# A change to a kernel

A Trainium2 kernel in raw Bass. Each change is traced through the code before it is run; then its result is given, and at the end why.

## The inputs

From the reference program:

~~~python
kernel_name = 'mk_decoder_preln_d2_seqx_r4_87e854'
~~~

The reference program's inputs, by name, type and shape:

~~~text
x: float32 [16, 256, 256]
ctx_1024: float32 [16, 256, 256]
fside_BxSxS2_0: float32 [16, 256, 256]
mask_BxS2_if1: int32 [16, 256]
L0_attn_q: float32 [256]
L0_attn_k: float32 [256]
L0_attn_log_decay: float32 [16]
L0_attn_norm_weight: float32 [256]
L0_attn_o_w: float32 [256, 256]
L0_xattn_Wq: float32 [256, 256]
L0_xattn_bq: float32 [256]
L0_xattn_Wk: float32 [256, 256]
L0_xattn_bk: float32 [256]
L0_xattn_Wv: float32 [256, 256]
L0_xattn_bv: float32 [256]
L0_xattn_Wo: float32 [256, 256]
L0_xattn_bo: float32 [256]
L0_ffn_gate_w: float32 [8, 256]
L0_ffn_w1: float32 [8, 256, 1024]
L0_ffn_b1: float32 [8, 1024]
L0_ffn_w2: float32 [8, 1024, 256]
L0_ffn_b2: float32 [8, 256]
L1_attn_ln1_g: float32 [256]
L1_attn_ln1_b: float32 [256]
L1_attn_ln2_g: float32 [256]
L1_attn_ln2_b: float32 [256]
L1_attn_time_decay: float32 [256]
L1_attn_time_first: float32 [256]
L1_attn_time_mix_k: float32 [256]
L1_attn_time_mix_v: float32 [256]
L1_attn_time_mix_r: float32 [256]
L1_attn_att_Wk: float32 [256, 256]
L1_attn_att_Wv: float32 [256, 256]
L1_attn_att_Wr: float32 [256, 256]
L1_attn_att_Wo: float32 [256, 256]
L1_attn_cm_k: float32 [256]
L1_attn_cm_r: float32 [256]
L1_attn_ffn_Wk: float32 [1024, 256]
L1_attn_ffn_Wr: float32 [256, 256]
L1_attn_ffn_Wv: float32 [256, 1024]
L1_xattn_Wq: float32 [256, 256]
L1_xattn_bq: float32 [256]
L1_xattn_Wk: float32 [256, 256]
L1_xattn_bk: float32 [256]
L1_xattn_Wv: float32 [256, 256]
L1_xattn_bv: float32 [256]
L1_xattn_Wo: float32 [256, 256]
L1_xattn_bo: float32 [256]
L1_xattn_lambda_bias: float32 []
L1_ffn_weight: float32 [256, 256]
L1_ffn_bias: float32 [256]
~~~

## The kernel

This version passes the check below. Parts that the changes do not touch are left out, as marked.

~~~python
from contextlib import ExitStack
import concourse.bass as bass
from concourse import mybir
F32 = mybir.dt.float32
BF16 = mybir.dt.bfloat16
F16 = mybir.dt.float16
FP8 = mybir.dt.float8e4
I32 = mybir.dt.int32
U32 = mybir.dt.uint32
ALU = mybir.AluOpType
ACT = mybir.ActivationFunctionType
AX = mybir.AxisListType
# ... lines 13 to 20 left out
DC = D // P
# ... lines 22 to 25 left out
HEAD = 1
class Chain:
    def __init__(self, eng, sem):
        self.eng, self.sem, self.n = eng, sem, 0
    def done(self, ins):
        self.n += 1
        return ins.then_inc(self.sem, 1)
    def wait(self):
        self.eng.wait_ge(self.sem, self.n)
    def close(self):
        self.wait()
        self.eng.sem_clear(self.sem)
        self.n = 0
def wait_alone(eng, stood, *waits):
    for sem, n in waits:
        eng.wait_ge(sem, n + HEAD)
    eng.sem_inc(stood, 1)
# ... lines 43 to 59 left out
def layer_norm_stats(dve, chain, src, stats, aggr, measured):
    for t in range(TB):
        chain.done(dve.bn_stats(stats[:, t, :], src(t)))
    chain.wait()
    for t in range(TB):
        last = dve.bn_aggr(aggr[:, t, :], stats[:, t, :])
    last.then_inc(measured, 1)
def inverse_root(pool, out, in_, scale, add, minus_half, summed, ready, turn, stood):
    pool.tensor_scalar(out, in_, scale, add, ALU.mult, ALU.add).then_inc(summed, 1)
    wait_alone(pool, stood, (summed, turn + 1))
    pool.tensor_tensor(out, out, minus_half, ALU.pow).then_inc(ready, 1)
def layer_norm_apply(dve, src, out, aggr, rstd, normed):
    for t in range(TB):
        last = dve.tensor_scalar(out(t), src(t), aggr[:, t, 0:1], rstd[:, t:t + 1], ALU.subtract, ALU.mult)
# ... lines 74 to 79 left out
    after = 1 if ahead == 1 else 3
# ... lines 81 to 88 left out
def has_next(b, ahead=1):
    return not isinstance(b, int) or b + ahead < B
# ... lines 91 to 125 left out
def decay_attention(nc, ins, X, x):
    with Phase(nc, "dec") as ph:
# ... lines 128 to 163 left out
        stood_p = ph.own("stood_p")
# ... lines 165 to 181 left out
        def _(pool):
# ... lines 183 to 193 left out
            def norm_root(n):
                wait_alone(pool, stood_p, (measured, n + 1))
                inverse_root(pool, rstd[:, :], aggr[:, :, 1], 1.0, LN_EPS, minus_half[:, :], var_eps, rstd_ready, n, stood_p)
# ... lines 197 to 199 left out
            for b, h, s in turns(pool, ahead=3):
                wait_alone(pool, stood_p, (sum_sq_ready, b + 1))
                inverse_root(pool, rms[:, :], sum_sq[:, :], 1.0 / D, 1e-6, minus_half[:, :], mean_eps, rms_ready, b, stood_p)
# ... lines 203 to 278 left out
        def _(dve):
            dve.wait_ge(loaded, 16 * n_loads)
            dve.tensor_tensor(qk[:, :], q_col[:, :], k_col[:, :], ALU.mult).then_inc(qk_ready, 1)
# ... lines 282 to 284 left out
            chain.wait()
# ... lines 286 to 294 left out
            def scan(n, s):
                dve.wait_ge(v_ready, n + 1 + HEAD)
                for c in range(DC):
                    last = dve.tensor_tensor_scan(o[:, s, c, :], lam[:, c:c + 1].broadcast_to([P, S]),
                                                  v[:, s, c, :], 0.0, ALU.mult, ALU.add)
# ... lines 300 to 309 left out
            for b, h, s in turns(dve, ahead=3):
# ... lines 311 to 319 left out
                for t in range(TB):
                    last = dve.scalar_tensor_tensor(tile_of(X, b, t), p_y[s][:, t * D:(t + 1) * D], rms[:, t:t + 1],
                                                    tile_of(X, b, t), ALU.mult, ALU.add)
# ... lines 323 to 325 left out
PAIRS = H // 2
UNITS = TB * PAIRS
# ... lines 328 to 331 left out
def cross_attention(nc, ins, X, layer, causal):
    low = causal
    DT = BF16 if low else F32
    name = f"L{layer}_xattn_"
    with Phase(nc, f"xa{layer}") as ph:
        ident = ph.sb("ident", [P, P], F32)
        ident_d = ph.sb("ident_d", [P, P], DT) if low else ident
# ... lines 339 to 341 left out
        cols_d = ph.sb("cols_d", [P, 2, DC])
        rows = ph.sb("rows", [P, 2, D])
        rows_d = ph.sb("rows_d", [P, 2, D], DT) if low else rows
        side = ph.sb("side", [P, 2, 4])
        parity = ph.sb("parity", [P, 2])
# ... lines 347 to 353 left out
        ctx_d = ph.sb("ctx_d", [P, TB, D], DT) if low else None
# ... lines 355 to 360 left out
        q_r = ph.sb("q_r", [P, DC, S], DT) if low else None
        q_f = ph.sb("q_f", [P, DC, S], DT) if low else None
        k_r = ph.sb("k_r", [P, DC, S], DT) if low else None
        v_r = ph.sb("v_r", [P, TB, D], DT) if low else None
        v_f = ph.sb("v_f", [P, TB, D], DT) if low else None
# ... lines 366 to 376 left out
        y_r = ph.sb("y_r", [P, TB, D], DT) if low else None
        y_f = ph.sb("y_f", [P, TB, D], DT if low else F32)
        p_a = [ph.ps(f"p_a{i}") for i in range(2)]
        p_ad = [a[:, :].bitcast(BF16)[:, 0:512] if low else a for a in p_a]
# ... lines 381 to 383 left out
        names = ("loaded_w loaded_c ident_ready turned freed consts cast ones_set "
                 "measured var_eps rstd_ready normed turned_x x_ready c_ready k_proj k_read q_proj q_read v_proj v_read "
                 "q_ready k_ready v_ready off_ready neg_ready scored shifted exped p_turned p_copied_a p_copied_v pv sums_read sums_turned "
                 "o_ready turned_o oT_ready y_ready y_read y_biased added chain_v chain_a chain_p stood_v stood_p").split()
        (loaded_w, loaded_c, ident_ready, turned, freed, consts, cast, ones_set,
         measured, var_eps, rstd_ready, normed, turned_x, x_ready, c_ready, k_proj, k_read, q_proj, q_read, v_proj, v_read,
         q_ready, k_ready, v_ready, off_ready, neg_ready, scored, shifted, exped, p_turned, p_copied_a, p_copied_v, pv, sums_read, sums_turned,
         o_ready, turned_o, oT_ready, y_ready, y_read, y_biased, added, chain_v, chain_a, chain_p, stood_v, stood_p) = (
            ph.own(n) if n.startswith(OWN) else ph.sem(n) for n in names)
        if not low:
            k_read, q_read, v_read, y_read = k_ready, q_ready, v_ready, y_biased
# ... lines 395 to 397 left out
        TURN, SUM = 2, 4
        AT_NORM, AT_X, AT_O, AT_K, AT_Y, AT_Q, AT_V = 1, 4, 7, 8, 9, 11, 13
        def keys(t):
            return (t + 1) * P if causal else S
        def live(b, m):
            return m >= 0 or not at(b, 0)
        def at(b, n):
            return isinstance(b, int) and b == n
        def has_before(b):
            return not at(b, 0)
        def tile_done(b, n):
            if n % PAIRS or not live(b, n - 1) or (at(b, B) and n > 0):
                return None
            return TB * b + n // PAIRS
        def has_next(b):
            return not isinstance(b, int) or b < B - 1
        @block.sync
        def _(sp):
            def load(b, h, s):
                sp.dma_start(ctx[:, s, :, :], ins["ctx_1024"][bass.ds(b, 1), :, :].rearrange("a (t p) d -> p (a t) d", p=P)).then_inc(ctx_in[s], 16)
                if causal:
                    sp.dma_start(raw[:, s, :], ins["mask_BxS2_if1"][bass.ds(b, 1), :].rearrange("a k -> (a k)").partition_broadcast(P)).then_inc(raw_in[s], 16)
                else:
                    sp.dma_start(raw[:, s, :, :], ins["fside_BxSxS2_0"][bass.ds(b, 1), :, :].rearrange("a (t p) k -> p (a t) k", p=P)).then_inc(raw_in[s], 16)
            load(0, 0, 0)
            for n, m in enumerate(("Wq", "Wk", "Wv", "Wo")):
                sp.dma_start(w_nat[:, n, :, :], ins[name + m].rearrange("(c p) d -> p c d", p=P)).then_inc(loaded_w, 16)
            with nc.allow_non_contiguous_dma(reason="vectors of 256 numbers"):
                for n, m in enumerate(("bq", "bk")):
                    sp.dma_start(cols[:, n, :], columns(ins[name + m])).then_inc(loaded_c, 16)
                for n, m in enumerate(("bv", "bo")):
                    sp.dma_start(rows[:, n, :], ins[name + m].partition_broadcast(P)).then_inc(loaded_c, 16)
                if not causal:
                    sp.dma_start(lam_b[:, :], ins["L1_xattn_lambda_bias"].partition_broadcast(P)).then_inc(loaded_c, 16)
            for b, h, s in turns(sp):
                if has_next(b):
                    if has_before(b):
                        sp.wait_ge(cast if low else turned_x, b + HEAD)
                        sp.wait_ge(neg_ready, b + HEAD)
                    load(b + 1, h + s, 1 - s)
        n_cols = 4 if causal else 5
        @block.gpsimd
        def _(pool):
            make_identity(pool, ident[:, :], ident_ready)
            chain = Chain(pool, chain_p)
            pool.wait_ge(ident_ready, 2 + HEAD)
            if low:
                chain.done(pool.tensor_copy(ident_d[:, :], ident[:, :]))
            chain.done(pool.memset(minus_half[:, :], -0.5))
            chain.done(pool.memset(v[:, :, :, :, :], 1.0))
            chain.done(pool.memset(side[:, :, :], -1.0 / DH ** 0.5))
            chain.wait()
            for n in range(2):
                chain.done(pool.affine_select(out=side[:, n, :], in_=side[:, n, :], compare_op=ALU.is_ge, fill=0.0,
                                              base=-DH * n, pattern=[[-2 * DH, 4]], channel_multiplier=1))
            chain.wait()
            for n in range(2):
                chain.done(pool.affine_select(out=side[:, n, :], in_=side[:, n, :], compare_op=ALU.is_ge, fill=0.0,
                                              base=DH * n + DH - 1, pattern=[[2 * DH, 4]], channel_multiplier=-1))
            chain.wait()
            pool.sem_inc(ones_set, 1)
            def prepare(b, h, s):
                if low:
                    pool.wait_ge(ctx_in[s], 16 * h + 16)
                    wait_alone(pool, stood_p, (turned_x, b))
                    pool.tensor_copy(ctx_d[:, :, :], ctx[:, s, :, :]).then_inc(cast, 1)
                wait_alone(pool, stood_p, (measured, b + 1))
                inverse_root(pool, rstd[:, :], aggr[:, :, 1], 1.0, LN_EPS, minus_half[:, :], var_eps, rstd_ready, b, stood_p)
                pool.wait_ge(raw_in[s], 16 * h + 16)
                if not isinstance(b, int) or b >= 2:
                    pool.wait_ge(shifted, UNITS * (b - 1) + HEAD)
                pool.sem_inc(stood_p, 1)
                if causal:
                    pool.tensor_scalar(key_off[:, s, :], raw[:, s, :], 0.0, OFF, ALU.is_le, ALU.mult).then_inc(off_ready, 1)
                    wait_alone(pool, stood_p, (off_ready, b + 1))
                    for t in range(TB):
                        last = pool.affine_select(out=neg[:, s, t, :], in_=key_off[:, s, :], compare_op=ALU.is_ge,
                                                  fill=OFF, base=t * P, pattern=[[-1, S]], channel_multiplier=1)
                    last.then_inc(neg_ready, 1)
                else:
# ... lines 478 to 495 stand in the diff
                    wait_alone(pool, stood_p, (pv, UNITS * (b - 1)))
                for t in range(TB):
                    chain.done(pool.tensor_tensor(v_f[:, t, :], v_r[:, t, :], rows_d[:, 0, :], ALU.add))
                chain.wait()
                pool.tensor_copy(v[:, s, :, :, 0:DH], v_f[:, :, :].rearrange("p t (h r) -> p t h r", r=DH)).then_inc(v_ready, 1)
            def add(b):
                wait_alone(pool, stood_p, (y_biased, b + 1))
                pool.tensor_tensor(X[:, bass.ds(TB * b, TB), :], y_f[:, :, :], X[:, bass.ds(TB * b, TB), :], ALU.add).then_inc(added, 1)
# ... lines 504 to 510 stand in the diff
                if has_next(b):
                    prepare(b + 1, h + s, 1 - s)
# ... lines 513 to 519 stand in the diff
            return (p_copied_a, (m + 1) // 2) if m % 2 else (p_copied_v, m // 2 + 1)
        @block.tensor
        def _(pe):
            def turn(bank, tiles, done):
                for c in range(DC):
                    for t in range(TB):
                        last = pe.transpose(bank[:, c * S + t * P:c * S + (t + 1) * P], tiles(t)[:, c * P:(c + 1) * P], ident_d[:, :])
                if done is not None:
                    last.then_inc(done, 1)
            def project(bank, n, src, done):
                for oc in range(DC):
                    for ic in range(DC):
                        last = pe.matmul(bank[:, oc * S:(oc + 1) * S], w[:, n, ic, oc * P:(oc + 1) * P],
                                         src[:, ic, :], start=(ic == 0), stop=(ic == DC - 1))
                last.then_inc(done, 1)
            def project_rows(bank, src, n, done):
                for t in range(TB):
                    for ic in range(DC):
                        last = pe.matmul(bank[:, t * D:(t + 1) * D], src[:, ic, t * P:(t + 1) * P], w[:, n, ic, :],
                                         start=(ic == 0), stop=(ic == DC - 1))
                last.then_inc(done, 1)
            def turn_inputs(b, h, s):
                pe.wait_ge(normed, b + 1 + HEAD)
                if low:
                    pe.wait_ge(cast, b + 1 + HEAD)
                else:
                    pe.wait_ge(ctx_in[s], 16 * h + 16)
                if not at(b, 0):
                    pe.wait_ge(v_read, b + HEAD)
                    pe.wait_ge(q_read, b + HEAD)
                turn(p_ad[0], lambda t: xn[:, t, :], None)
                turn(p_ad[1], lambda t: ctx_d[:, t, :] if low else ctx[:, s, t, :], turned_x)
            def project_keys(b):
                pe.wait_ge(c_ready, b + 1 + HEAD)
                project(p_a[1], 1, cT, k_proj)
            def project_queries(b):
                pe.wait_ge(x_ready, b + 1 + HEAD)
                pe.wait_ge(k_read, b + 1 + HEAD)
                project(p_a[1], 0, xT, q_proj)
            def project_values(b):
                if not at(b, 0) and not at(b, 1):
                    pe.wait_ge(y_read, b - 1 + HEAD)
                project_rows(p_a[0], cT, 2, v_proj)
            def scores(b, s, n):
                t, j = divmod(n, PAIRS)
                if n == 0:
                    pe.wait_ge(q_ready, b + 1 + HEAD)
                    pe.wait_ge(k_ready, b + 1 + HEAD)
                if live(b, n - 2):
                    pe.wait_ge(shifted, UNITS * b + n - 1 + HEAD)
                for e in range(2):
                    h = 2 * j + e
                    c, r = h // 8, 32 * (h % 8 // 2)
                    last = pe.matmul(p_s[n % 2][:, e * S:e * S + keys(t)], q[r:r + 32, s, e, c, t * P:(t + 1) * P],
                                     k[r:r + 32, s, c, 0:keys(t)], start=True, stop=True)
                last.then_inc(scored, 1)
            def turn_unit(b, m):
                t = m % UNITS // PAIRS
                pe.wait_ge(exped, UNITS * b + m + 1 + HEAD)
                if live(b, m - 2):
                    former, count = copied(m - 2)
                    pe.wait_ge(former, UNITS // 2 * b + count + HEAD)
                for e in range(2):
                    for kt in range(keys(t) // P):
                        last = pe.transpose(p_p[m % 2][:, (e * TB + kt) * P:(e * TB + kt + 1) * P],
                                            pr[:, m % RB, e, kt * P:(kt + 1) * P], ident[:, :])
                last.then_inc(p_turned, 1)
            def sum_unit(b, s, m):
                t, j = divmod(m % UNITS, PAIRS)
                nk = keys(t) // P
                own, count = copied(m)
                pe.wait_ge(own, UNITS // 2 * b + count + HEAD)
                if j == 0:
                    if t == 0:
                        pe.wait_ge(v_ready, b + 1 + HEAD)
                    if not at(b, 0):
                        pe.wait_ge(o_ready, TB * (b - 1) + t + 1 + HEAD)
                for e in range(2):
                    h = 2 * j + e
                    for kt in range(nk):
# ... lines 600 to 609 left out
            if not low:
# ... lines 611 to 613 left out
            pe.wait_ge(freed, (1 if low else 4) + HEAD)
# ... lines 615 to 619 left out
            for b, h, s in turns(pe, drain=True):
                for n in range(UNITS):
                    if at(b, B) and n > AT_Y:
                        break
                    if not at(b, B):
                        scores(b, s, n)
                    if live(b, n - TURN) and (not at(b, B) or n < TURN):
                        turn_unit(b, n - TURN)
                    if live(b, n - SUM) and (not at(b, B) or n < SUM):
                        sum_unit(b, s if n >= SUM else 1 - s, n - SUM)
                    done = tile_done(b, n - SUM - 1)
                    if done is not None:
                        turn_sums((n - SUM - 2) % UNITS // PAIRS, done)
# ... lines 633 to 644 left out
                    if n == AT_Q and has_next(b):
# ... lines 646 to 648 left out
        def turned_unit(m):
            nk = keys(m % UNITS // PAIRS) // P
            return prT[:, m % RB, :, 0:nk, :], p_p[m % 2][:, :].rearrange("p (e k q) -> p e k q", e=2, k=TB)[:, :, 0:nk, :]
        @block.scalar
        def _(act):
            def read_x(b):
                act.wait_ge(turned_x, b + 1 + HEAD)
                if not at(b, 0):
                    act.wait_ge(q_proj, b + HEAD)
                act.activation(flat(xT[:, :, :]), p_ad[0][:, :], ACT.Copy).then_inc(x_ready, 1)
            def read_keys(b):
                act.wait_ge(k_proj, b + 1 + HEAD)
                if not at(b, 0):
                    act.wait_ge(k_ready, b + HEAD)
                act.activation(flat(k_r[:, :, :]), p_a[1][:, :], ACT.Copy).then_inc(k_read, 1)
            def read_queries(b, s):
                act.wait_ge(q_proj, b + 1 + HEAD)
                if low:
                    if not at(b, 0):
                        act.wait_ge(q_ready, b + HEAD)
                    act.activation(flat(q_r[:, :, :]), p_a[1][:, :], ACT.Copy).then_inc(q_read, 1)
                else:
                    if not at(b, 0):
                        act.wait_ge(scored, UNITS * (b - 1) + HEAD)
                    for e in range(2):
                        for c in range(DC):
                            last = act.activation(q[:, s, e, c, :], p_a[1][:, c * S:(c + 1) * S], ACT.Identity,
                                                  bias=q_bias[:, c, e:e + 1], scale=parity[:, e:e + 1])
                    last.then_inc(q_ready, 1)
            def read_values(b):
                act.wait_ge(v_proj, b + 1 + HEAD)
                if not at(b, 0):
                    act.wait_ge(v_ready, b + HEAD)
                act.activation(flat(v_r[:, :, :]), p_a[0][:, :], ACT.Copy).then_inc(v_read, 1)
            act.wait_ge(loaded_w, 64)
            if low:
                act.activation(w[:, :, :, :], w_nat[:, :, :, :], ACT.Copy).then_inc(freed, 1)
            else:
                evacuate_blocks(act, [flat(w[:, n, :, :]) for n in range(4)], p_a, turned, freed)
            act.wait_ge(consts, 1 + HEAD)
            read_x(0)
            if low:
                read_keys(0)
            read_queries(0, 0)
            if low:
                read_values(0)
            for b, h, s in turns(act, drain=True):
                for n in range(UNITS):
                    if at(b, B) and n > AT_Y:
                        break
                    if not at(b, B):
                        t = n // PAIRS
                        act.wait_ge(shifted, UNITS * b + n + 1 + HEAD)
                        if live(b, n - RB):
                            act.wait_ge(p_turned, UNITS * b + n - RB + 1 + HEAD)
                        for e in range(2):
                            last = act.activation(pr[:, n % RB, e, 0:keys(t)], sc[:, n % RB, e, 0:keys(t)], ACT.Exp,
                                                  bias=nmax[:, n % RB, e:e + 1], scale=-1.0)
                        last.then_inc(exped, 1)
                    m = n - TURN
                    if m % 2 == 1 and live(b, m) and (not at(b, B) or n < TURN):
                        act.wait_ge(p_turned, UNITS * b + m + 1 + HEAD)
                        if live(b, m - RB):
                            act.wait_ge(pv, UNITS * b + m - RB + 1 + HEAD)
                        act.activation(*turned_unit(m), ACT.Copy).then_inc(p_copied_a, 1)
                    done = tile_done(b, n - SUM)
                    if done is not None:
                        act.wait_ge(pv, UNITS * b + n - SUM + HEAD)
                        if not (at(b, 0)):
                            act.wait_ge(sums_turned, done - 1 + HEAD)
                        act.activation(flat(sums[:, :, :]), p_o[(n - SUM - 1) % UNITS // PAIRS][:, :], ACT.Copy).then_inc(sums_read, 1)
                    if n == AT_X and has_next(b):
                        read_x(b + 1)
                    if n == AT_O and has_before(b):
                        act.wait_ge(turned_o, b + HEAD)
                        if not at(b, 1):
                            act.wait_ge(y_ready, b - 1 + HEAD)
                        act.activation(flat(oT[:, :, :]), p_ad[0][:, :], ACT.Copy).then_inc(oT_ready, 1)
                    if n == AT_K and has_next(b) and low:
                        read_keys(b + 1)
                    if n == AT_Y and has_before(b) and low:
                        act.wait_ge(y_ready, b + HEAD)
                        if not at(b, 1):
                            act.wait_ge(y_biased, b - 1 + HEAD)
                        act.activation(flat(y_r[:, :, :]), p_a[0][:, :], ACT.Copy).then_inc(y_read, 1)
                    if n == AT_Q and has_next(b):
                        read_queries(b + 1, 1 - s)
                    if n == AT_V and has_next(b) and low:
                        read_values(b + 1)
        @block.vector
        def _(dve):
            chain = Chain(dve, chain_v)
            def measure(b):
                layer_norm_stats(dve, chain, lambda t: tile_of(X, b, t), stats, aggr, measured)
            def norm(b):
                dve.wait_ge(rstd_ready, b + 1 + HEAD)
                if not at(b, 0):
                    dve.wait_ge(turned_x, b + HEAD)
                layer_norm_apply(dve, lambda t: tile_of(X, b, t), lambda t: xn[:, t, :], aggr, rstd, normed)
            def read_context(b):
                dve.wait_ge(turned_x, b + 1 + HEAD)
                if not at(b, 0):
                    dve.wait_ge(v_proj, b + HEAD)
                dve.tensor_copy(flat(cT[:, :, :]), p_ad[1][:, :]).then_inc(c_ready, 1)
            def finish_keys(b, s):
                dve.wait_ge(k_read if low else k_proj, b + 1 + HEAD)
                if not at(b, 0):
                    dve.wait_ge(scored, UNITS * (b - 1) + HEAD)
                for c in range(DC):
                    last = dve.tensor_scalar(k[:, s, c, :], k_r[:, c, :] if low else p_a[1][:, c * S:(c + 1) * S],
                                             cols_d[:, 1, c:c + 1], None, ALU.add)
# ... lines 760 to 765 stand in the diff
                    dve.wait_ge(pv, UNITS * (b - 1) + HEAD)
                for t in range(TB):
                    last = dve.tensor_tensor(v[:, s, t, :, 0:DH], p_a[0][:, t * D:(t + 1) * D].rearrange("p (h r) -> p h r", r=DH),
                                             rows[:, 0, :].rearrange("p (h r) -> p h r", r=DH), ALU.add)
                last.then_inc(v_ready, 1)
            dve.wait_ge(loaded_c, 16 * n_cols)
            dve.wait_ge(ones_set, 1 + HEAD)
            chain.done(dve.tensor_reduce(parity[:, :], side[:, :, :], AX.X, ALU.add))
            if low:
                chain.done(dve.tensor_copy(rows_d[:, :, :], rows[:, :, :]))
                chain.done(dve.tensor_copy(q_r[:, 0, 0:2 * DC], flat(cols[:, :, :])))
                chain.wait()
                chain.done(dve.tensor_copy(flat(cols_d[:, :, :]), q_r[:, 0, 0:2 * DC]))
            else:
                chain.wait()
                for e in range(2):
                    chain.done(dve.tensor_scalar(q_bias[:, :, e], cols[:, 0, :], parity[:, e:e + 1], None, ALU.mult))
                chain.done(dve.tensor_copy(cols_d[:, :, :], cols[:, :, :]))
                chain.done(dve.tensor_scalar(lam_b[:, :], lam_b[:, :], -1.0, None, ALU.mult))
            chain.wait()
            dve.sem_inc(consts, 1)
            measure(0)
# ... lines 788 to 794 stand in the diff
                for n in range(UNITS):
                    if at(b, B) and n > AT_Y + 1:
                        break
                    if not at(b, B):
                        t = n // PAIRS
                        if n == 0:
                            dve.wait_ge(neg_ready, b + 1 + HEAD)
                            dve.sem_inc(stood_v, 1)
                        if live(b, n - RB):
                            wait_alone(dve, stood_v, (scored, UNITS * b + n + 1), (exped, UNITS * b + n - RB + 1))
                        else:
                            dve.wait_ge(scored, UNITS * b + n + 1 + HEAD)
                        for e in range(2):
                            last = dve.tensor_tensor_reduce(
                                out=sc[:, n % RB, e, 0:keys(t)], in0=p_s[n % 2][:, e * S:e * S + keys(t)],
                                in1=neg[:, s, t, 0:keys(t)], scale=1.0, scalar=3e38, op0=ALU.add, op1=ALU.min,
                                accum_out=nmax[:, n % RB, e:e + 1])
                        last.then_inc(shifted, 1)
                    m = n - TURN
                    if m % 2 == 0 and live(b, m) and (not at(b, B) or n < TURN):
                        dve.wait_ge(p_turned, UNITS * b + m + 1 + HEAD)
                        if live(b, m - RB):
                            dve.wait_ge(pv, UNITS * b + m - RB + 1 + HEAD)
                        dve.tensor_copy(*turned_unit(m)).then_inc(p_copied_v, 1)
                    m = n - SUM - 2
                    done = tile_done(b, m)
                    if done is not None:
                        t = (m - 1) % UNITS // PAIRS
                        dve.wait_ge(sums_turned, done + HEAD)
                        heads = p_o[t][:, 0:H * VW].rearrange("p (h r) -> p h r", r=VW)
                        chain.done(dve.reciprocal(inv[:, t, :], heads[:, :, DH]))
                        chain.wait()
                        if m > 0 and not at(b, 0) and not at(b, 1):
                            dve.wait_ge(turned_o, b - 1 + HEAD)
                        dve.tensor_tensor(o[:, t, :].rearrange("p (h r) -> p h r", r=DH), heads[:, :, 0:DH],
                                          inv[:, t, :].unsqueeze(2).broadcast_to([P, H, DH]), ALU.mult).then_inc(o_ready, 1)
                    if n == AT_NORM and has_next(b):
                        measure(b + 1)
                    if n == AT_NORM + 1 and has_next(b):
                        norm(b + 1)
                    if n == AT_X and has_next(b):
                        read_context(b + 1)
                    if n == AT_K + 1 and has_next(b):
                        finish_keys(b + 1, 1 - s)
                    if n == AT_Y + 1 and has_before(b):
                        dve.wait_ge(y_read if low else y_ready, b + HEAD)
                        y_src = flat(y_r[:, :, :]) if low else p_a[0][:, :]
                        if not at(b, 1):
                            dve.wait_ge(added, b - 1 + HEAD)
# ... lines 844 to 849 stand in the diff
            dve.wait_ge(added, B + HEAD)
G = 256
TG = G // P
NG = 2 * B * S // G + E - 1
RING = 3
GR = 8
def experts_ffn(nc, ins, X):
    rows_in = nc.dram_tensor("moe_rows_in", (NG * G, D), F32, kind="Internal").ap()
    rows_out = nc.dram_tensor("moe_rows_out", (NG * G, D), F32, kind="Internal").ap()
    with Phase(nc, "moe") as ph:
        ident = ph.sb("ident", [P, P])
        below = ph.sb("below", [P, P])
        ones = ph.sb("ones", [P, P])
        zeros = ph.sb("zeros", [P, D])
        minus_half = ph.sb("minus_half", [P, TB])
        gate = ph.sb("gate", [E, D])
        gateT = ph.sb("gateT", [P, DC, E])
        b1_nat = ph.sb("b1_nat", [E * HC, P])
        b1 = ph.sb("b1", [P, E * HC])
        b2 = ph.sb("b2", [P, E, D])
        stats = ph.sb("stats", [P, TB, 6])
        aggr = ph.sb("aggr", [P, TB, 2])
        rstd = ph.sb("rstd", [P, TB])
        XN = ph.sb("XN", [P, NT, D])
        XN_s = [ph.sb(f"XN_s{i}", [P, TB, D]) for i in range(2)]
        xT = ph.sb("xT", [P, 2, DC, S])
        lg = ph.sb("lg", [P, NT, E])
        falling = ph.sb("falling", [P, E])
        ramp_i = ph.sb("ramp_i", [P, NG], I32)
        ramp = ph.sb("ramp", [P, NG])
        steps = ph.sb("steps", [P, B])
        best = ph.sb("best", [P, 2, NT])
        pick = ph.sb("pick", [P, 2, NT, E])
        cand = ph.sb("cand", [P, NT, E])
        cmax = ph.sb("cmax", [P, NT])
        lg2 = ph.sb("lg2", [P, NT, E])
        probs = ph.sb("probs", [P, NT, E])
        zsum = ph.sb("zsum", [P, NT])
        gap = ph.sb("gap", [P, NT])
        wsum = ph.sb("wsum", [P, NT])
        wt = ph.sb("wt", [P, 2, NT])
        both = ph.sb("both", [P, NT, E])
        before = ph.sb("before", [P, NT, E])
        total = ph.sb("total", [P, NT, E])
        upto = ph.sb("upto", [P, NT, E])
        over = ph.sb("over", [P, E, B])
        ngroups = ph.sb("ngroups", [P, E])
        gend = ph.sb("gend", [P, E])
        gstart = ph.sb("gstart", [P, E])
        passed = ph.sb("passed", [P, NG, E - 1])
        owner = ph.sb("owner", [P, NG])
        owner_i = ph.sb("owner_i", [P, NG], I32)
        place = ph.sb("place", [P, 2, NT])
        place_i = ph.sb("place_i", [P, 2, NT], U32)
        w1 = ph.sb("w1", [P, RING, DC, HID])
        w2 = ph.sb("w2", [P, RING, HC, D])
        gx = ph.sb("gx", [P, RING, TG, D])
        gT = ph.sb("gT", [P, RING, DC, G])
        hT = ph.sb("hT", [P, HC, G])
        gy = ph.sb("gy", [P, RING, TG, D])
        got = ph.sb("got", [P, GR, D])
        p_t = ph.ps("p_t")
        p_c = ph.ps("p_c")
        p_h = [ph.ps(f"p_h{i}") for i in range(3)]
        p_y = ph.ps("p_y")
        names = ("loaded zeroed ident_ready set_up turned freed measured var_eps rstd_ready normed noted turned_x xT_ready logits lg_read "
                 "gap_ready exp_ready both_ready counted routed scattered gT_turned gT_ready hidden gelu_ready y_ready gy_ready stored "
                 "combined chain_v chain_p stood_p").split()
        s_ = {n: ph.own(n) if n.startswith(OWN) else ph.sem(n) for n in names}
        fed = [ph.own(f"fed{i}") for i in range(RING)]
        kept = [ph.sem(f"kept{i}") for i in range(RING)]
        gathered = [ph.own(f"gathered{i}") for i in range(GR)]
        block = ph.block()
        def groups(eng):
            for r in range(RING):
                yield 0, r, r
            with eng.Fori(0, NG // RING - 2) as i:
                for r in range(RING):
                    yield i + 1, RING * (i + 1) + r, r
            for r in range(RING):
# ... lines 930 to 961 left out
        def _(pool):
# ... lines 963 to 968 left out
            chain.wait()
# ... lines 970 to 972 left out
            chain.wait()
            chain.done(pool.tensor_scalar(falling[:, :], ramp[:, 0:E], -1.0, float(E), ALU.mult, ALU.add))
            chain.done(pool.tensor_scalar(steps[:, :], ramp[:, 0:B], float(G), None, ALU.mult))
            chain.wait()
            pool.sem_inc(s_["set_up"], 1)
            for b in range(2):
                wait_alone(pool, s_["stood_p"], (s_["measured"], b + 1))
                inverse_root(pool, rstd[:, :], aggr[:, :, 1], 1.0, LN_EPS, minus_half[:, :], s_["var_eps"], s_["rstd_ready"], b, s_["stood_p"])
            for b, h, s in turns(pool, ahead=2):
                if has_next(b, 2):
                    wait_alone(pool, s_["stood_p"], (s_["measured"], b + 3))
                    inverse_root(pool, rstd[:, :], aggr[:, :, 1], 1.0, LN_EPS, minus_half[:, :], s_["var_eps"], s_["rstd_ready"], b + 2, s_["stood_p"])
# ... lines 985 to 1103 left out
        def _(dve):
            chain = Chain(dve, s_["chain_v"])
            def step(ins_):
                chain.done(ins_)
                chain.wait()
# ... lines 1109 to 1135 left out
            for k, src in ((0, lg), (1, lg2)):
                step(dve.tensor_reduce(best[:, k, :], src[:, :, :], AX.X, ALU.max))
                step(dve.tensor_tensor(cand[:, :, :], src[:, :, :], by_tile(best[:, k, :]), ALU.is_equal))
                step(dve.tensor_tensor(cand[:, :, :], cand[:, :, :], by_expert(falling[:, :]), ALU.mult))
                step(dve.tensor_reduce(cmax[:, :], cand[:, :, :], AX.X, ALU.max))
                step(dve.tensor_tensor(pick[:, k, :, :], cand[:, :, :], by_tile(cmax[:, :]), ALU.is_equal))
                if k == 0:
                    step(dve.scalar_tensor_tensor(flat(lg2[:, :, :]), flat(pick[:, 0, :, :]), -OFF, flat(lg[:, :, :]), ALU.mult, ALU.add))
# ... lines 1144 to 1146 left out
            chain.wait()
# ... lines 1148 to 1151 left out
            step(dve.tensor_tensor(wt[:, 1, :], gap[:, :], wt[:, 0, :], ALU.mult))
# ... lines 1153 to 1155 left out
            for k in range(2):
                chain.done(dve.tensor_tensor(wt[:, k, :], wt[:, k, :], wsum[:, :], ALU.mult))
            dve.wait_ge(s_["counted"], 1 + HEAD)
            step(dve.tensor_copy(total[:, :, :].rearrange("p t e -> p (t e)"), p_t[:, 0:NT * E]))
            for e in range(E):
                chain.done(dve.tensor_tensor_scan(upto[:, :, e], ones[:, 0:NT], total[:, :, e], 0.0, ALU.mult, ALU.add))
            chain.wait()
# ... lines 1163 to 1165 left out
            step(dve.tensor_tensor_scan(gend[:, :], ones[:, 0:E], ngroups[:, :], 0.0, ALU.mult, ALU.add))
            step(dve.tensor_tensor(gstart[:, :], gend[:, :], ngroups[:, :], ALU.subtract))
            step(dve.tensor_scalar(gstart[:, :], gstart[:, :], float(G), None, ALU.mult))
# ... lines 1169 to 1171 left out
            for k in range(2):
                step(dve.tensor_tensor(cand[:, :, :], pick[:, k, :, :], before[:, :, :], ALU.mult))
# ... lines 1174 to 1194 left out
            for n in range(2 * NT):
# ... lines 1196 to 1199 left out
                dve.scalar_tensor_tensor(X[:, t, :], got[:, n % GR, :], wt[:, k, t:t + 1], X[:, t, :], ALU.mult, ALU.add).then_inc(s_["combined"], 1)
            dve.wait_ge(s_["combined"], 2 * NT + HEAD)
R_CAP = 85.0
def time_channel_mix(nc, ins, X):
    L = "L1_attn_"
    with Phase(nc, "mix") as ph:
# ... lines 1206 to 1216 left out
        at = {n: i for i, n in enumerate(vec_names)}
        def col(n, c):
            return vec[:, at[n], c:c + 1]
# ... lines 1220 to 1256 left out
        names = ("loaded ident_ready set_up turned freed consts turned_x xa_ready mixed_ready projected vals_ready run_ready "
                 "d_fall d_gain top_ready d_old d_new fall_ready gain_ready old_ready new_ready r_capped er_ready scans_ready "
                 "part_a part_b part_c out_ready att_ready turned_m xc_ready mixed2_ready hidden relu_ready squared r2_ready "
                 "r2_capped kv_ready er2_ready g_ready g_sum added chain_v chain_p stood_v stood_p").split()
# ... lines 1261 to 1279 left out
        def _(pool):
# ... lines 1281 to 1288 left out
            chain.wait()
            pool.sem_inc(s_["set_up"], 1)
            chain.close()
            def root(k, b):
                wait_alone(pool, s_["stood_p"], (measured[k], b + 1))
                inverse_root(pool, rstd[:, k, :], aggr[:, k, :, 1], 1.0, LN_EPS, minus_half[:, :], var_eps[k], rstd_ready[k], b, s_["stood_p"])
# ... lines 1295 to 1299 left out
            def combine(n):
                pool.wait_ge(s_["new_ready"], n + 1 + HEAD)
                pool.wait_ge(s_["vals_ready"], n + 1 + HEAD)
                pool.tensor_tensor(a[:, :, :], e_new[:, :, :], vals[:, :, :], ALU.mult).then_inc(s_["part_a"], 1)
                pool.wait_ge(s_["scans_ready"], n + 1 + HEAD)
                pool.wait_ge(s_["old_ready"], n + 1 + HEAD)
                pool.tensor_tensor(a2[:, :, :], e_old[:, :, :], num[:, :, 0:S], ALU.mult).then_inc(s_["part_b"], 1)
# ... lines 1307 to 1396 left out
        def _(act):
# ... lines 1398 to 1403 left out
            act.activation(decay[:, :], vec[:, at["time_decay"], :], ACT.Exp).then_inc(s_["freed"], 1)
# ... lines 1405 to 1455 left out
        def _(dve):
            chain = Chain(dve, s_["chain_v"])
            dve.wait_ge(s_["freed"], n_blocks + 1 + HEAD)
            chain.done(dve.tensor_scalar(decay[:, :], decay[:, :], -1.0, None, ALU.mult))
            chain.wait()
# ... lines 1461 to 1467 left out
            def mix(out, name, src, change, done):
                for c in range(DC):
                    last = dve.scalar_tensor_tensor(out[:, c, :], change[:, c, :], col(name, c), src[:, c, 0:S], ALU.mult, ALU.add)
# ... lines 1471 to 1482 left out
            def mix_time(n):
                dve.wait_ge(s_["xa_ready"], n + 1 + HEAD)
                chain.done(dve.tensor_tensor(dif[:, :, :], xa[:, :, 1:S + 1], xa[:, :, 0:S], ALU.subtract))
                chain.wait()
# ... lines 1487 to 1504 left out
            def run_sums(n):
                dve.wait_ge(s_["gain_ready"], n + 1 + HEAD)
                dve.wait_ge(s_["vals_ready"], n + 1 + HEAD)
                chain.done(dve.tensor_tensor(gain_v[:, :, :], gain[:, :, :], vals[:, :, :], ALU.mult))
                dve.wait_ge(s_["fall_ready"], n + 1 + HEAD)
                for c in range(DC):
                    chain.done(dve.tensor_tensor_scan(den[:, c, 1:S + 1], fall[:, c, :], gain[:, c, :], 0.0, ALU.mult, ALU.add))
                chain.wait()
                for c in range(DC):
                    last = dve.tensor_tensor_scan(num[:, c, 1:S + 1], fall[:, c, :], gain_v[:, c, :], 0.0, ALU.mult, ALU.add)
                last.then_inc(s_["scans_ready"], 1)
            def finish_time(n):
                dve.wait_ge(s_["old_ready"], n + 1 + HEAD)
                dve.wait_ge(s_["new_ready"], n + 1 + HEAD)
                chain.done(dve.tensor_tensor(a3[:, :, :], e_old[:, :, :], den[:, :, 0:S], ALU.mult))
                chain.wait()
                chain.done(dve.tensor_tensor(a3[:, :, :], a3[:, :, :], e_new[:, :, :], ALU.add))
                dve.wait_ge(s_["er_ready"], n + 1 + HEAD)
                chain.wait()
                chain.done(dve.scalar_tensor_tensor(flat(a3[:, :, :]), flat(e_r[:, :, :]), 1.0, flat(a3[:, :, :]), ALU.add, ALU.mult))
                chain.wait()
                chain.done(dve.reciprocal(a3[:, :, :], a3[:, :, :]))
                chain.wait()
                dve.wait_ge(s_["part_c"], n + 1 + HEAD)
                dve.tensor_tensor(mixed_out[:, :, :], a[:, :, :], a3[:, :, :], ALU.mult).then_inc(s_["out_ready"], 1)
# ... lines 1530 to 1547 left out
            for b, h, s in turns(dve, ahead=2):
# ... lines 1549 to 1551 left out
                chain.wait()
# ... lines 1553 to 1560 left out
                chain.wait()
# ... lines 1562 to 1576 left out
                chain.wait()
# ... lines 1578 to 1582 left out
                chain.wait()
                dve.wait_ge(s_["kv_ready"], b + 1 + HEAD)
                dve.tensor_tensor(flat(g[:, :, :]), p_kv[:, :], flat(g[:, :, :]), ALU.mult).then_inc(s_["g_ready"], 1)
                chain.close()
            dve.wait_ge(s_["added"], B + HEAD)
def float8_ffn(nc, ins, X, out):
    FAR = 128.0
    with Phase(nc, "ffn") as ph:
# ... lines 1591 to 1613 left out
        names = ("loaded ident_ready ident_b_ready w_ready w_turned wt_ready measured var_eps rstd_ready normed quantised turned_x xT_ready "
                 "y_ready y_read biased added stored chain_v stood_p").split()
# ... lines 1616 to 1627 left out
        def _(pool):
# ... lines 1629 to 1633 left out
            def norm_root(n):
                wait_alone(pool, s_["stood_p"], (s_["measured"], n + 1))
                inverse_root(pool, rstd[:, :], aggr[:, :, 1], 1.0, LN_EPS, minus_half[:, :], s_["var_eps"], s_["rstd_ready"], n, s_["stood_p"])
# ... lines 1637 to 1699 left out
        def _(dve):
            chain = Chain(dve, s_["chain_v"])
            def step(ins_):
                chain.done(ins_)
                chain.wait()
# ... lines 1705 to 1709 left out
            step(dve.tensor_scalar(far[:, :, :], w_nat[:, :, :], 0.25, None, ALU.mult))
            step(dve.tensor_copy(far8[:, :, :], far[:, :, :], saturate=False))
            step(dve.tensor_copy(far[:, :, :], far8[:, :, :]))
            step(dve.tensor_tensor(is_far[:, :, :], w_nat[:, :, :], w_nat[:, :, :], ALU.mult))
            step(dve.tensor_scalar(is_far[:, :, :], is_far[:, :, :], FAR * FAR, None, ALU.is_gt))
            step(dve.scalar_tensor_tensor(flat(far[:, :, :]), flat(far[:, :, :]), 4.0, flat(near[:, :, :]), ALU.mult, ALU.subtract))
            step(dve.tensor_tensor(far[:, :, :], far[:, :, :], is_far[:, :, :], ALU.mult))
# ... lines 1717 to 1721 left out
            def norm(n):
                dve.wait_ge(s_["rstd_ready"], n + 1 + HEAD)
                for t in range(TB):
                    chain.done(dve.tensor_scalar(xn[:, t, :], tile_of(X, n, t), aggr[:, t, 0:1], rstd[:, t:t + 1], ALU.subtract, ALU.mult))
                chain.wait()
# ... lines 1727 to 1786 left out
~~~

## The check

Each version is built for the chip and then run in the instruction-level simulator with its race detector on. The run must end, and the outputs must be finite and agree with the reference within bounds. A version can fail by a data race, a semaphore race, a deadlock, NaN or inf, wrong values, a read of memory that it has not written, or a refusal by the build. The simulator fills memory that was never written with NaN and refuses most reads of bytes that still belong to an earlier tile. The race detector takes semaphore waits and drains, with what follows from them, as order. Queue order serves between TensorE's matmuls and transposes, except in the row-tile case below; on another engine it does not order a compute instruction's write after an earlier compute instruction's read, whatever the distance. It also counts as data races, when nothing orders them, two engines on one PSUM bank and 32-partition quadrant, reads included; two matmuls from different row tiles of one tiling mode into one bank and quadrant; and two Pool instructions in which different Q7 cores both read or both write the same 16 partitions, the cores being counted from each operand's start partition. A wait on an engine's compute instruction covers its earlier compute instructions. Most reads of SBUF or PSUM bytes last written under another tensor's name are refused, padding included.

## Change 1, to the kernel above

~~~diff
--- before.py
+++ after.py
@@ -478,18 +478,6 @@
                     pool.tensor_scalar(neg[:, s, :, :], raw[:, s, :, :], lam_b[:, 0:1], None, ALU.mult).then_inc(neg_ready, 1)
             if not causal:
                 pool.wait_ge(consts, 1 + HEAD)
-            def finish_queries(b, s):
-                wait_alone(pool, stood_p, (q_read, b + 1))
-                if not at(b, 0):
-                    wait_alone(pool, stood_p, (scored, UNITS * (b - 1)))
-                for c in range(DC):
-                    chain.done(pool.tensor_scalar(q_f[:, c, :], q_r[:, c, :], cols_d[:, 0, c:c + 1], None, ALU.add))
-                chain.wait()
-                for e in range(2):
-                    last = pool.tensor_scalar(q[:, s, e, :, :], q_f[:, :, :], parity[:, e:e + 1], None, ALU.mult)
-                    if e == 0:
-                        chain.done(last)
-                last.then_inc(q_ready, 1)
             def finish_values(b, s):
                 wait_alone(pool, stood_p, (v_read, b + 1))
                 if not at(b, 0):
@@ -504,7 +492,6 @@
             prepare(0, 0, 0)
             if low:
                 pool.wait_ge(consts, 1 + HEAD)
-                finish_queries(0, 0)
                 finish_values(0, 0)
             chain.close()
             for b, h, s in turns(pool, drain=True):
@@ -513,7 +500,6 @@
                 if has_before(b):
                     add(b - 1)
                 if has_next(b) and low:
-                    finish_queries(b + 1, 1 - s)
                     finish_values(b + 1, 1 - s)
                 chain.close()
         def copied(m):
@@ -760,6 +746,16 @@
                     if c < DC - 1:
                         chain.done(last)
                 last.then_inc(k_ready, 1)
+            def finish_queries(b, s):
+                dve.wait_ge(q_read, b + 1 + HEAD)
+                if not at(b, 0):
+                    dve.wait_ge(scored, UNITS * (b - 1) + HEAD)
+                for c in range(DC):
+                    chain.done(dve.tensor_scalar(q_f[:, c, :], q_r[:, c, :], cols_d[:, 0, c:c + 1], None, ALU.add))
+                chain.wait()
+                for e in range(2):
+                    last = dve.tensor_scalar(q[:, s, e, :, :], q_f[:, :, :], parity[:, e:e + 1], None, ALU.mult)
+                last.then_inc(q_ready, 1)
             def finish_values(b, s):
                 dve.wait_ge(v_proj, b + 1 + HEAD)
                 if not at(b, 0):
@@ -788,7 +784,9 @@
             norm(0)
             read_context(0)
             finish_keys(0, 0)
-            if not low:
+            if low:
+                finish_queries(0, 0)
+            else:
                 finish_values(0, 0)
             chain.close()
             for b, h, s in turns(dve, drain=True):
@@ -844,6 +842,8 @@
                         for t in range(TB):
                             last = dve.tensor_tensor(y_f[:, t, :], y_src[:, t * D:(t + 1) * D], rows_d[:, 1, :], ALU.add)
                         last.then_inc(y_biased, 1)
+                    if n == AT_Q + 1 and has_next(b) and low:
+                        finish_queries(b + 1, 1 - s)
                     if n == AT_V + 1 and has_next(b) and not low:
                         finish_values(b + 1, 1 - s)
                 chain.close()
~~~

### Trace

1. Hunks in order.
 - Hunk 1 removes Pool's `finish_queries`: buffers `q_r`, `q_f`, `q`; scalars `cols_d`, `parity`; semaphores `q_read`, `scored`, `q_ready`, `chain_p`, `stood_p`.
 - Hunk 2 removes the Pool prologue call for batch 0.
 - Hunk 3 removes the Pool loop call for batch b+1.
 - Hunk 4 adds `finish_queries` on Vector, with plain waits, `chain_v`, and no increment on the e=0 write.
 - Hunk 5 calls it in the Vector prologue after `finish_keys(0, 0)` when `low`.
 - Hunk 6 calls it at `n == AT_Q + 1`, which is 12, for batch b+1 and slot 1-s.
 No shape, tile or PSUM bank changes.

2. Sizes. `c, r = h // 8, 32 * (h % 8 // 2)` with heads paired gives 16 heads over DC = 2 chunks, so PAIRS = 8; with TB = 2, UNITS = 16. AT_K = 8, AT_Q = 11 and AT_V = 13 all lie inside the 16 trips.

3. Pool after the removal (hunks 1 to 3). Did anything left on Pool rest on them?
 - `v` is guarded by its own `wait_alone(pool, stood_p, (pv, UNITS * (b - 1)))`, and `neg` by `shifted`.
 - `v_f` is rewritten for b+1 after the copy that read it for b. Pool first waits `v_read` b+2, which ACT gives only after `act.wait_ge(v_ready, b + HEAD)` for that batch, and the copy itself increments `v_ready`.
 - `ctx_d` waits `turned_x`, and `add` waits `y_biased`.
 - `chain_p` is counted as the code is built, and `chain.close()` clears it every trip, so fewer increments stay consistent.
 - `stood_p` is incremented less often. The printed lines of this phase show no wait on it.

4. Prologue, are the operands written? `cols_d` and `parity` come from Vector through `chain.done`, and `chain.wait()` stands before `dve.sem_inc(consts, 1)`. The Trainium skill's Vector page warns that a same-engine read after a write needs a semaphore; that wait supplies it. `q_r` was first used as scratch for rounding the biases. ACT overwrites it only after `act.wait_ge(consts, 1 + HEAD)`, and Vector reads it after `dve.wait_ge(q_read, b + 1 + HEAD)`, so the bytes are the projected queries.

5. Prologue, does it block? Vector, in `finish_queries(0, 0)`, wants `q_read` at 1+HEAD. ACT runs `read_x(0)`, `read_keys(0)`, `read_queries(0, 0)`. The last wants `q_proj`, from a PE call waiting on `x_ready` and `k_read`, both ACT's. Those go back to `turned_x`, which wants `normed` and `cast`. Vector issued `norm(0)` earlier, and `cast` precedes Pool's own wait on `measured`, which Vector also gave earlier. Nothing asks for a Vector instruction placed after the new call. PE's prologue calls themselves are in left-out lines.

6. Inside the new body. The two adds write `q_f[:, 0, :]` and `q_f[:, 1, :]`, each with `chain.done`; `chain.wait()` waits for the full count, then both multiplies read `q_f`. That closes the read after write. The multiplies write disjoint `q[:, s, 0]` and `q[:, s, 1]`. Is e=0 published, having no increment? `last.then_inc(q_ready, 1)` sits on e=1, and a wait on an engine's compute instruction covers its earlier compute instructions, so PE's `pe.wait_ge(q_ready, b + 1 + HEAD)` sees both.

7. Later trips: `q_f` is overwritten for b+1 by the engine that read it for b. Queue order does not order a Vector write after an earlier Vector read, so a path is needed.
 - Batch 0 to 1: the e=1 read increments `q_ready`; PE's `scores(0, s, 0)` waits on it and increments `scored`; Vector waits `scored` at 1+HEAD at n=0 of b=0, long before n=12.
 - A second path runs through ACT: `read_queries(1)` waits `q_ready` at 1+HEAD before giving the `q_read` that Vector awaits.
 - Middle trip b=5 writing batch 6: batch 5's reads raised `q_ready` to 6, which `scores(5, s, 0)` required.
 Both paths cover e=0 as well, since it precedes e=1.

8. `q_r` and `q` reuse. ACT rewrites `q_r` for b after `act.wait_ge(q_ready, b + HEAD)`; the adds that read it come earlier on Vector than the increment, so they are covered. `q` slot 1-s for b+1 was last read by batch b-1's scores. The wait `scored, UNITS * (b - 1) + HEAD`, with b+1 put in, is 16b+HEAD, all of batch b-1. For batch 1 it is HEAD alone, and slot 1 has no earlier reader.

9. Loop deadlock question: Vector at n=12 now stands until ACT's n=11 `read_queries`.
 - ACT at n=11 wants `shifted` 16b+12, given by Vector at n=11, and `p_turned` for unit 9, from PE's n=11.
 - PE at n=11: `scores` wants `shifted` 16b+10; unit 9's turn wants `exped` 16b+10 and the copy of unit 7, which is ACT's; `sum_unit` for 7 has j=7, so no `o_ready` wait arises there.
 - `project_queries(b+1)` wants `x_ready` (ACT n=4) and `k_read` (ACT n=8).
 All of these precede Vector's n=12 call. The left-out lines 646 to 648 follow `if n == AT_Q and has_next(b):` and presumably hold the projection, but are not seen.

10. Could the Vector stall starve Pool or the next batch? Pool's `finish_values(b+1)` wants `v_read`, given by ACT at n=13. ACT's n=13 needs Vector's n=13 `shifted`, reached once n=12 finishes. Vector waits for no Pool value between n=12 and the end of the trip. At b+1, PE wants `q_ready` b+2, raised in the previous trip. In the last real trip and the drain trip `has_next` is false, so no call is made for a batch that does not exist.

11. Counters. `q_ready` in the `low` layer now rises from Vector alone, once per batch, as before from Pool. `chain_v` gains two increments, waited for at their full total; `chain.close()` waits and then clears on Vector. Waits inside `finish_queries` compare with every `chain_v` increment issued so far, so no substitute increment can meet them.

12. Legality. All operands are SBUF, so no bank conflict arises. The scalars are `[P, 1]` pointers used one per instruction; `q_r` and `q_f` are BF16 with an FP32 `cols_d` scalar, a mix the skill's scalar-operand section allows. Every operand starts at partition 0. No accumulator output is used, and add then multiply rounds `q_f` to the same dtype as before.

13. Weighing. No fault was found. The riskiest new access is Vector's rewrite of `q_f` after its own reads, closed by `pe.wait_ge(q_ready, b + 1 + HEAD)` feeding `scored`, and again by ACT's `q_ready` wait before `q_read`. The next risk, a cycle at n=12, closes on the printed waits except for the unseen placement of the PE calls. The forecast is a pass.

Verdict before the run: it passes the check (chance of passing: 92 in 100).

### Result

The version passed the check.

## Why change 1 passed

A near version deadlocked:

~~~text
DeadlockException: Deadlock detected!
simulate(): machine quiescent with 5 timeline(s) still parked — deadlock:
  The program has branches, so an instruction said to be still to come may never run.
  Core 0: PE is stuck at I-1215 (EventSemaphore, just before kernel.py:559): xa0_q_ready (Sem121) is 2 and must be >= 3. Everything found on this core that adds to it has run; SP I-689 (EventSemaphore) is the last in program order.
  Core 0: ACT is stuck at I-2217 (RegisterAlu, just before kernel.py:691): xa0_shifted (Sem127) is 17 and must be >= 18. DVE I-11686 (ISA, kernel.py:806) would add 1, but comes 5 instructions after I-2815, where DVE is stuck; 47 more instructions would add to it.
[cut]
~~~

From that version to this one:

~~~diff
--- before.py
+++ after.py
@@ -843,4 +843,6 @@
                             last = dve.tensor_tensor(y_f[:, t, :], y_src[:, t * D:(t + 1) * D], rows_d[:, 1, :], ALU.add)
                         last.then_inc(y_biased, 1)
+                    if n == AT_Q + 1 and has_next(b) and low:
+                        finish_queries(b + 1, 1 - s)
                     if n == AT_V + 1 and has_next(b) and not low:
                         finish_values(b + 1, 1 - s)
~~~

The change moves the producer of `q_ready` from Pool to Vector, so both removed Pool calls need a replacement: the prologue call for batch 0, and the loop call that keeps one `q_ready` increment per batch. The line that keeps the second is `if n == AT_Q + 1 and has_next(b) and low:` with `finish_queries(b + 1, 1 - s)`.

The near version lacks just those two lines. Its PE stops with `xa0_q_ready` at 2, needing 3. The code gives those numbers: HEAD is 1, the prologue call adds one, and `pe.wait_ge(q_ready, b + 1 + HEAD)` asks 3 for batch 1. The message says everything found that adds to the semaphore has run. ACT waits for `xa0_shifted` at 18, which is 16 * 1 + 0 + 1 + 1, and finds 17: all 16 units of batch 0 plus HEAD. Vector is parked before the instruction that would add to it, likely for batch 1's scores; the cut message does not show that.

The placement holds as well. At n = 12 Vector waits for the `q_read` that ACT gives at n = 11, and the printed waits leading there need nothing behind the new call. `q_f` may be rewritten because `scored` and ACT's `q_ready` wait follow the former reads. The rule comes from the code and the message: where the awaited count rises by one per batch, each new batch needs its own increment.

On a chip. No chip run of this version is shown, and a pass in the simulator leaves that open.

The trace in hindsight. The forecast was right. Step 11 decided it: `q_ready` rises "from Vector alone, once per batch", which is what the near version lost. Steps 9 and 10 add that the loop call does not block the other engines, and steps 7 and 8 close the reuse of `q_f`, `q_r` and `q`. 

Step 9 rested on left-out lines for the place of `project_queries`, and said so; step 5 did the same for PE's prologue calls. The pass settles both in the simulator only: no cycle arises there. Step 12's FP32 for `cols_d` leans on a default dtype that is not printed; the build accepted the mix. Step 9 left out Vector's own n = 12 waits on `scored` and `p_turned`, which also close on the printed waits, with the same reservation about PE's left-out lines.

To carry over. When the producer of a per-batch semaphore moves to another engine, check that every removed call, prologue and loop alike, has a replacement, and that at its new place in the loop the engine waits only on work that does not depend on anything behind the call.
